# A change to a kernel

A Trainium2 kernel in raw Bass. Each change is traced through the code before it is run; then its result is given, and at the end why.

## The inputs

From the reference program:

~~~python
kernel_name = 'mk_gnn_preln_d1_gnn_r8_f757e2'
_drawn_inputs = setup_inputs
def setup_inputs(seed: int=0):
    np.random.seed(seed)
    _w = jnp.asarray
    def _rec_inputs():
        import jax
        import jax.numpy as jnp
        _gk = jax.random.key(seed)
        x = -0.0005121 + 1.001 * jax.random.normal(jax.random.fold_in(_gk, 1), (6250, 64), jnp.float32)
        src = jax.random.randint(jax.random.fold_in(_gk, 2), (200000,), 0, 6250, jnp.int32)
        dst = jax.random.randint(jax.random.fold_in(_gk, 3), (200000,), 0, 6250, jnp.int32)
        _o = jnp.argsort(dst, stable=True)
        src = src[_o]
        dst = dst[_o]
        node_vec = jax.random.uniform(jax.random.fold_in(_gk, 12), (6250,), jnp.float32, 0.0, 0.999957)
        return (x, src, dst, node_vec)
    x, src, dst, node_vec = _rec_inputs()
    def _L0_gnn_setup():
        import jax, jax.numpy as jnp
        import numpy as np
        N_NODES = 6250
        N_EDGES = 50000
        D_IN = 64
        D_OUT = 64
        G_HID = 128
        F_HID = 64
        HEADS = 4
        NEG_SLOPE = 0.2
        def _lrelu(v):
            return jnp.where(v >= 0, v, NEG_SLOPE * v)
        key = jax.random.key(seed)
        ks = jax.random.split(key, 8)
        x = jax.random.normal(ks[0], (N_NODES, D_IN), dtype=jnp.float32)
        edge_index = jax.random.randint(ks[1], (2, N_EDGES), 0, N_NODES, dtype=jnp.int64)
        pos = jax.random.uniform(ks[2], (N_NODES,), dtype=jnp.float32)
        s = 0.05
        gate_w1 = jax.random.normal(ks[3], (HEADS, F_HID, 2 * D_IN), dtype=jnp.float32) * s
        gate_w2 = jax.random.normal(ks[4], (HEADS, 1, F_HID), dtype=jnp.float32) * s
        msg_w1 = jax.random.normal(ks[5], (HEADS, G_HID, 2 * D_IN), dtype=jnp.float32) * s
        msg_w2 = jax.random.normal(ks[6], (HEADS, D_OUT, G_HID), dtype=jnp.float32) * s
        return {'x': x, 'edge_index': edge_index, 'pos': pos, 'gate_w1': gate_w1, 'gate_w2': gate_w2, 'msg_w1': msg_w1, 'msg_w2': msg_w2}
    _L0_gnn_all = _L0_gnn_setup()
    _L0_gnn_in = {k: v for k, v in _L0_gnn_all.items() if k in ('gate_w1', 'gate_w2', 'msg_w1', 'msg_w2')}
    del _L0_gnn_all
    return {'x': x, 'src': src, 'dst': dst, 'node_vec': node_vec, 'L0_gnn_gate_w1': _L0_gnn_in['gate_w1'], 'L0_gnn_gate_w2': _L0_gnn_in['gate_w2'], 'L0_gnn_msg_w1': _L0_gnn_in['msg_w1'], 'L0_gnn_msg_w2': _L0_gnn_in['msg_w2']}
def setup_inputs(seed=0):
    import zlib
    import numpy as np
    out = dict(_drawn_inputs(seed))
    spreads = {}
    factors = {}
    for name, (base, spread) in spreads.items():
        noise = np.random.default_rng([zlib.crc32(name.encode()), seed]).standard_normal(out[name].shape)
        drawn = base * np.exp(spread * noise) if base else spread * noise
        out[name] = jnp.asarray(drawn.astype(out[name].dtype))
    for name, factor in factors.items():
        out[name] = (out[name] * factor).astype(out[name].dtype)
    return out
~~~

## The kernel

This version passes the check below. Parts that the changes do not touch are left out, as marked.

~~~python
from contextlib import ExitStack
import concourse.bass as bass
from concourse import mybir
F32 = mybir.dt.float32
F16 = mybir.dt.float16
BF16 = mybir.dt.bfloat16
I32 = mybir.dt.int32
ALU = mybir.AluOpType
ACT = mybir.ActivationFunctionType
AX = mybir.AxisListType
RMAX = bass.bass_isa.ReduceOp.max
P = 128
NEG_SLOPE = 0.2
EPS = 1e-5
GROUP = 256
TILES = GROUP // P
SLOTS = 6
BATCH = 8
H_SCALE = 256.0
PAD_KEY = 255
def gnn_preln_kernel(nc, x, src, dst, node_vec, gate_w1, gate_w2, msg_w1, msg_w2, out):
    N, D = x.shape
    E = src.shape[0]
    HEADS, G_HID, _ = msg_w1.shape
    F_HID = gate_w1.shape[1]
    assert D == 64 and G_HID == P and F_HID == 64 and HEADS == 4
    BLOCKS = -(-N // P)
    LAST = N - (BLOCKS - 1) * P
    BUCKETS = BLOCKS + 1
    NJ = -(-E // P)
    NJ += -NJ % (2 * BATCH)
    FULL = E // NJ
    REST = E - FULL * NJ
    GROUPS = (P * NJ + BUCKETS * (GROUP - 1)) // GROUP
    GROUPS += -GROUPS % SLOTS
    BODIES = GROUPS // SLOTS
    T = GROUPS * TILES
    TC = -(-T // P)
    HID_CHUNKS = (HEADS * F_HID + HEADS * G_HID) // P
    PAIRS = HID_CHUNKS // 2
    VALS = HEADS * D
    VROW = VALS + HEADS + 1
    HROW = D + 1
    assert FULL == P - 1 and BUCKETS <= F_HID and D * 2 == P
    key_d = nc.dram_tensor("key_d", [P, T], I32).ap()
    key_flat = key_d.rearrange("p (t o) -> (p t) o", o=1)
    place_d = nc.dram_tensor("place_d", [TC * P, P], BF16).ap()
    place_flat = place_d.rearrange("t p -> (t p)")
    node_d = nc.dram_tensor("node_d", [BUCKETS * P, HROW], F32).ap()
    with ExitStack() as ctx:
        def sb(name, shape, dt):
            return ctx.enter_context(nc.sbuf_tensor(name, shape, dt))
        def ps(name, shape, dt=F32):
            return ctx.enter_context(nc.psum_tensor(name, shape, dt))
        def sem(name):
            return ctx.enter_context(nc.semaphore(name))
# ... lines 57 to 59 left out
        before = sb("before", [P, P], F32)
# ... lines 61 to 65 left out
        xs = sb("xs", [P, BLOCKS, D], F32)
# ... lines 67 to 69 left out
        stat = sb("stat", [P, 6, BLOCKS], F32)
        pos_rows = sb("pos_rows", [64, P], F32)
        w1 = sb("w1", [P, HID_CHUNKS, P], F32)
        w1_hi = sb("w1_hi", [P, HID_CHUNKS, P], F16)
        w1_lo = sb("w1_lo", [P, HID_CHUNKS, P], F16)
        w2 = sb("w2", [P, 2, P], F32)
        w2t = sb("w2t", [P, HEADS, D], F32)
        gw2 = sb("gw2", [P, 2, HEADS], F32)
        gw2s = sb("gw2s", [P, 2, HEADS], F32)
        wmax = sb("wmax", [P, 6], F32)
        wexp = sb("wexp", [P, 3], I32)
# ... lines 81 to 116 left out
        feat = sb("feat", [P, 2, 2, GROUP], F16)
        hidden = sb("hidden", [P, 2, PAIRS, 2, GROUP], F32)
        alpha = sb("alpha", [P, 2, TILES, HEADS], F32)
        expa = sb("expa", [P, 2, TILES, HEADS], F32)
        hid_s = sb("hid_s", [P, PAIRS, 2, GROUP], F32)
        alpha_s = sb("alpha_s", [P, TILES, HEADS], F32)
        beta_s = sb("beta_s", [P, TILES, VALS], F32)
        beta = sb("beta", [P, 2, TILES, VALS], F32)
# ... lines 125 to 128 left out
        ps_a = [ps(f"ps_a{c}", [P, 2, GROUP]) for c in range(PAIRS)]
        ps_x = ps("ps_x", [P, 2, GROUP])
        ps_b = ps("ps_b", [P, TILES, VALS])
        ps_g = ps("ps_g", [P, 512])[:, 0:TILES * HEADS].rearrange("p (t h) -> p t h", h=HEADS)
        ps_s = ps("ps_s", [P, 512])[:, 0:VROW]
        ps_t = ps("ps_t", [P, 8, P], BF16)
        ps_pos = ps_b[:, :, :].rearrange("p t v -> p (t v)")[:, 0:64]
        ps_a_flat = [ps_a[c][:, :, :].rearrange("p a g -> p (a g)") for c in range(PAIRS)]
        ps_w = [ps_a[c][:, 0, :].rearrange("p (a e) -> p a e", a=2) for c in range(PAIRS)]
# ... lines 138 to 146 left out
        s_wt = sem("s_wt")
        s_wmax = sem("s_wmax")
        s_wmaxa = sem("s_wmaxa")
        s_wcopy = sem("s_wcopy")
        s_node = sem("s_node")
# ... lines 152 to 181 left out
        s_hid = sem("s_hid")
        s_gate = sem("s_gate")
        s_hids = sem("s_hids")
        s_alphas = sem("s_alphas")
        s_betas = sem("s_betas")
        s_alpha = sem("s_alpha")
        s_expa = sem("s_expa")
        s_l2 = sem("s_l2")
        s_beta = sem("s_beta")
        s_wgt = sem("s_wgt")
        s_vals = sem("s_vals")
# ... lines 193 to 199 left out
        N_CONST = 11
        N_XIN = 4
        N_WIN = 6
# ... lines 203 to 231 left out
            def load(g, i, u):
                blk = sp.value_load(blk_row[0:1, bass.ds(g, 1)], min_val=0, max_val=BLOCKS)
                if i is not None:
                    sp.wait_ge(s_x, SLOTS * i + u - SLOTS + 1)
                    sp.wait_ge(s_pick, SLOTS * i + u - SLOTS + 1)
                sp.dma_start(hblk[:, u, :], node_d[bass.ds(blk * P, P), 0:D]).then_inc(s_in[u], 16)
                sp.dma_start(place_bc[:, u, :],
                             place_flat[bass.ds(g * GROUP, GROUP)].rearrange("(o n) -> o n", o=1)
                             .to_broadcast([P, GROUP])).then_inc(s_in[u], 16)
# ... lines 241 to 251 left out
        def _(pool):
# ... lines 253 to 270 left out
            pool.memset(rank[:, :], 0.0).then_inc(s_const, 1)
            pool.wait_ge(s_wmax, 1)
            pool.partition_all_reduce(wmax[:, 1:2], wmax[:, 0:1], P, RMAX).then_inc(s_wmaxa, 1)
            pool.wait_ge(s_const, N_CONST)
            pool.wait_ge(s_picked, 1)
            pool.tensor_tensor(rank[:, :], rank[:, :], picked[:, 0, :], ALU.add).then_inc(s_rank, 1)
            pool.wait_ge(s_picked, 2)
            pool.wait_ge(s_rank, 1)
            pool.tensor_tensor(rank[:, :], rank[:, :], picked[:, 1, :], ALU.add).then_inc(s_rank, 1)
            with pool.Fori(1, BUCKETS // 2) as b2:
                for u in range(2):
                    pool.wait_ge(s_picked, b2 * 2 + u + 1)
                    pool.wait_ge(s_rank, b2 * 2 + u)
                    pool.tensor_tensor(rank[:, :], rank[:, :], picked[:, u, :], ALU.add).then_inc(s_rank, 1)
            pool.wait_ge(s_pad, 16)
            def scatter(staged, u):
                pool.wait_ge(s_staged, staged)
                pool.sem_inc(s_seen, 1)
                for k in range(BATCH):
                    pool.indirect_dma_start(
                        out=key_flat, out_offset=bass.IndirectOffsetOnAxis(ap=stage_addr[:, u, k:k + 1], axis=0),
                        in_=stage_key[:, u, k:k + 1], in_offset=None).then_inc(s_scat[u], 16)
# ... lines 293 to 297 left out
            def gather(g, i, u):
                if i is not None:
# ... lines 300 to 302 left out
                    pool.sem_inc(s_seen, 1)
                pool.tensor_copy(idx[:, u, :], sdst[:, bass.ds(g * TILES, TILES)]).then_inc(s_idx, 1)
                pool.wait_ge(s_idx, g + 1)
                pool.sem_inc(s_seen, 1)
# ... lines 307 to 310 left out
            def weigh(g, s):
                pool.wait_ge(s_wgt, g + 1)
                pool.wait_ge(s_beta, g + 1)
                pool.tensor_tensor(vals[:, s, :, 0:VALS].rearrange("p t (h d) -> p t h d", d=D),
                                   beta[:, s, :, :].rearrange("p t (h d) -> p t h d", d=D),
                                   vals[:, s, :, VALS:VALS + HEADS].unsqueeze(3).to_broadcast([P, TILES, HEADS, D]),
                                   ALU.mult).then_inc(s_vals, 1)
            def step(i, u, last=False):
                g = i * SLOTS + u
                if u == 0:
                    if not (isinstance(i, int) and i == 0):
                        gather(g + SLOTS - 1, i, SLOTS - 1)
                elif not last:
                    gather(g + SLOTS - 1, i + 1, u - 1)
                weigh(g, u % 2)
# ... lines 326 to 335 left out
        def _(act):
            act.wait_ge(s_pre, 5)
            for h in range(HEADS):
                act.dma_start(gw2[(h % 2) * F_HID:(h % 2 + 1) * F_HID, h // 2, h:h + 1],
                              gate_w2[h, :, :].rearrange("o f -> f o")).then_inc(s_win, 16)
            act.wait_ge(s_var, 1)
            act.activation(stat[:, 3, :], stat[:, 2, :], ACT.Sqrt).then_inc(s_std, 1)
            act.wait_ge(s_blk, 1)
            act.activation(sign_out[:, :], blk_b[:, :], ACT.Sign, bias=bias[:, 0:1],
                           accum_out=sign_sum[:, 0:1]).then_inc(s_sign, 1)
            with act.Fori(1, BUCKETS) as b:
                act.wait_ge(s_sign, b)
                act.activation(bias[:, :], bias[:, :], ACT.Copy, bias=-1.0).then_inc(s_bias, 1)
                act.wait_ge(s_bias, b)
                act.activation(sign_out[:, :], blk_b[:, :], ACT.Sign, bias=bias[:, 0:1],
                               accum_out=sign_sum[:, bass.ds(b, 1)]).then_inc(s_sign, 1)
            def scaled(g, c):
                act.wait_ge(s_l1, g * PAIRS + c + 1)
                if not (isinstance(g, int) and g < 1):
                    act.wait_ge(s_hid, g * PAIRS + (c - PAIRS + 1))
                act.activation(hid_s[:, c, :, :], ps_a[c][:, :, :], ACT.Copy, scale=NEG_SLOPE).then_inc(s_hids, 1)
            def copy_feat(g, s):
                act.wait_ge(s_x, g + 1)
                act.activation(feat[:, s, :, :], ps_x[:, :, :], ACT.Copy).then_inc(s_feat, 1)
            def step(g, s, left=3):
                early = isinstance(g, int) and g < 2
                if left > 2:
                    copy_feat(g + 2, s)
                if left > 1:
                    for c in range(PAIRS):
                        scaled(g + 1, c)
                act.wait_ge(s_gate, g + 1)
                if not (isinstance(g, int) and g < 1):
                    act.wait_ge(s_alpha, g)
                act.activation(alpha_s[:, :, :], ps_g[:, :, :], ACT.Copy, scale=NEG_SLOPE).then_inc(s_alphas, 1)
                act.wait_ge(s_alpha, g + 1)
                if not early:
                    act.wait_ge(s_wgt, g - 1)
                act.activation(expa[:, s, :, :], alpha[:, s, :, :], ACT.Exp).then_inc(s_expa, 1)
                act.wait_ge(s_l2, g + 1)
                if not (isinstance(g, int) and g < 1):
                    act.wait_ge(s_beta, g)
                act.activation(beta_s[:, :, :], ps_b[:, :, :], ACT.Copy, scale=NEG_SLOPE).then_inc(s_betas, 1)
            copy_feat(0, 0)
            copy_feat(1, 1)
            for c in range(PAIRS):
                scaled(0, c)
            for u in range(SLOTS):
                step(u, u % 2)
            with act.Fori(1, BODIES - 1) as i:
                for u in range(SLOTS):
                    step(i * SLOTS + u, u % 2)
            for u in range(SLOTS):
                step((BODIES - 1) * SLOTS + u, u % 2, left=SLOTS - u)
        @block.vector
        def _(dve):
            chain = [0]
            def link(ins):
                chain[0] += 1
                ins.then_inc(s_v, 1)
                dve.wait_ge(s_v, chain[0])
            dve.memset(src_i[96:P, :], BLOCKS * P).then_inc(s_pre, 1)
            dve.memset(dst_i[96:P, :], 0).then_inc(s_pre, 1)
            dve.memset(xs[:, BLOCKS - 1, :], 0.0).then_inc(s_pre, 1)
            dve.memset(gw2[:, :, :], 0.0)
            dve.memset(pos_rows[:, :], 0.0).then_inc(s_pre, 1)
# ... lines 402 to 419 left out
            link(dve.tensor_reduce(stat[:, 0, :], h32[:, :, :], AX.X, ALU.add))
            dve.tensor_scalar(stat[:, 2, :], stat[:, 0, :], 1.0 / D, EPS, ALU.mult, ALU.add).then_inc(s_var, 1)
            dve.wait_ge(s_std, 1)
            link(dve.reciprocal(stat[:, 4, :], stat[:, 3, :]))
            link(dve.tensor_scalar(stat[:, 5, :], stat[:, 4, :], H_SCALE, None, ALU.mult))
            link(dve.tensor_tensor(xc[:, :, :], xc[:, :, :],
                                   stat[:, 5, :].unsqueeze(2).to_broadcast([P, BLOCKS, D]), ALU.mult))
            link(dve.tensor_scalar(h32[:, :, :], xc[:, :, :], 0.0, None, ALU.max))
            link(dve.tensor_copy(node_h[:, :, 0:D], h32[:, :, :]))
            link(dve.tensor_tensor(node_h[:, :, D:2 * D], h32[:, :, :], node_h[:, :, 0:D], ALU.subtract))
            dve.wait_ge(s_wt, 1)
            dve.tensor_copy(node[:, 0:BLOCKS, D:HROW].rearrange("p b o -> p (b o)"),
                            ps_pos[:, 0:BLOCKS]).then_inc(s_node, 1)
            dve.wait_ge(s_win, 16 * (N_WIN + HEADS))
            link(dve.tensor_reduce(wmax[:, 2:3], w1[:, :, :].rearrange("p c e -> p (c e)"), AX.X, ALU.max))
            link(dve.tensor_reduce(wmax[:, 3:4], w1[:, :, :].rearrange("p c e -> p (c e)"), AX.X, ALU.min))
            link(dve.tensor_scalar(wmax[:, 4:5], wmax[:, 3:4], -1.0, 1e-30, ALU.mult, ALU.max))
            dve.tensor_tensor(wmax[:, 0:1], wmax[:, 2:3], wmax[:, 4:5], ALU.max).then_inc(s_wmax, 1)
            dve.wait_ge(s_wmaxa, 1)
            link(dve.tensor_scalar(wexp[:, 0:1], wmax[:, 1:2].bitcast(I32), 23, None, ALU.logical_shift_right))
            link(dve.tensor_scalar(wexp[:, 1:2], wexp[:, 0:1], -1.0, 264.0, ALU.mult, ALU.add))
            link(dve.tensor_scalar(wexp[:, 2:3], wexp[:, 0:1], -10.0, None, ALU.add))
            link(dve.tensor_scalar(wexp[:, 1:3], wexp[:, 1:3], 23, None, ALU.logical_shift_left))
            scale = wexp[:, 1:2].bitcast(F32)
            unscale = wexp[:, 2:3].bitcast(F32)
            dve.wait_ge(s_wt, 1 + PAIRS)
            for c in range(PAIRS):
                link(dve.tensor_scalar(w1[:, 2 * c:2 * c + 2, :], ps_w[c], scale, None, ALU.mult))
            link(dve.tensor_copy(w1_hi[:, :, :], w1[:, :, :]))
            link(dve.tensor_tensor(w1_lo[:, :, :], w1[:, :, :], w1_hi[:, :, :], ALU.subtract))
            dve.wait_ge(s_wt, 5)
            link(dve.tensor_scalar(w2t[:, :, :], ps_x[:, 0, :].rearrange("p (h d) -> p h d", d=D),
                                   unscale, 1.0 / H_SCALE, ALU.mult, ALU.mult))
            dve.tensor_scalar(gw2s[:, :, :], gw2[:, :, :], unscale, 1.0 / H_SCALE,
                              ALU.mult, ALU.mult).then_inc(s_wcopy, 1)
            dve.wait_ge(s_sign, BUCKETS)
            link(dve.memset(sign_sum[:, BUCKETS:BUCKETS + 1], -float(NJ)))
            link(dve.tensor_tensor(count[:, :], sign_sum[:, 0:BUCKETS], sign_sum[:, 1:BUCKETS + 1], ALU.subtract))
            dve.tensor_scalar(count[:, :], count[:, :], 0.5, None, ALU.mult).then_inc(s_count, 1)
            dve.wait_ge(s_pref, 1)
            link(dve.tensor_scalar(grp_i[:, :], ps_s[:, BUCKETS:2 * BUCKETS], float(GROUP - 1), None, ALU.add))
# ... lines 461 to 497 left out
            def stage(j, u):
                dve.tensor_copy(stage_addr[:, u, :], rank_i[:, bass.ds(j, BATCH)]).then_inc(s_staged, 1)
                dve.tensor_copy(stage_key[:, u, :], dst_i[:, bass.ds(j, BATCH)]).then_inc(s_staged, 1)
# ... lines 501 to 514 left out
            dve.tensor_copy(place_t[:, 8:TC, :], ps_t[:, 0:TC - 8, :]).then_inc(s_ptc, 1)
            def compare(g, i, u):
                dve.wait_ge(s_in[u], (i + 1) * 32)
                if not (isinstance(g, int) and g < 2):
                    dve.wait_ge(s_x, g - 1)
                dve.tensor_scalar(pick[:, u % 2, :], place_bc[:, u, :], iota_col[:, 0:1], None,
                                  ALU.is_equal).then_inc(s_pick, 1)
            def leaky(g, s, c):
                dve.wait_ge(s_hids, g * PAIRS + c + 1)
                dve.tensor_tensor(hidden[:, s, c, :, :], ps_a[c][:, :, :], hid_s[:, c, :, :], ALU.max).then_inc(s_hid, 1)
            def add_up(g, blk):
                dve.wait_ge(s_seg, g + 1)
                if isinstance(g, int) and g < 1:
                    dve.wait_ge(s_clear, 1)
                else:
                    dve.wait_ge(s_acc, g)
                row = acc[:, bass.ds(blk, 1), :].rearrange("p b r -> p (b r)")
                dve.tensor_tensor(row, row, ps_s[:, :], ALU.add).then_inc(s_acc, 1)
            def step(i, u, left=4):
                g = i * SLOTS + u
                s = u % 2
                early = isinstance(g, int) and g < 2
                if not early:
                    blk = dve.value_load(blk_row[0:1, bass.ds(g - 2, 1)], min_val=0, max_val=BLOCKS)
                if left > 3:
                    compare(g + 3, i + (u + 3) // SLOTS, (u + 3) % SLOTS)
                if left > 1:
                    leaky(g + 1, 1 - s, 0)
                if not early:
                    dve.wait_ge(s_seg, g - 1)
                dve.tensor_tensor(leave[:, s, :, :], iota_row[:, :].unsqueeze(1).to_broadcast([P, TILES, P]),
                                  splace[:, bass.ds(g * TILES, TILES)].unsqueeze(2).to_broadcast([P, TILES, P]),
                                  ALU.is_equal).then_inc(s_leave, 1)
                if not early:
                    add_up(g - 2, blk)
                if left > 1:
                    leaky(g + 1, 1 - s, 1)
                    leaky(g + 1, 1 - s, 2)
                dve.wait_ge(s_alphas, g + 1)
                dve.tensor_tensor(alpha[:, s, :, :], ps_g[:, :, :], alpha_s[:, :, :], ALU.max).then_inc(s_alpha, 1)
                dve.wait_ge(s_expa, g + 1)
                dve.tensor_tensor(vals[:, s, :, VALS:VALS + HEADS], expa[:, s, :, :],
                                  rows[:, u, :, D:HROW].to_broadcast([P, TILES, HEADS]),
                                  ALU.mult).then_inc(s_wgt, 1)
                dve.wait_ge(s_betas, g + 1)
                if not early:
                    dve.wait_ge(s_vals, g - 1)
                dve.tensor_tensor(beta[:, s, :, :], ps_b[:, :, :], beta_s[:, :, :], ALU.max).then_inc(s_beta, 1)
            for g in range(3):
                compare(g, 0, g)
            for c in range(PAIRS):
                leaky(0, 0, c)
# ... lines 567 to 575 left out
            dve.wait_ge(s_acc, GROUPS)
# ... lines 577 to 590 left out
            dve.scalar_tensor_tensor(xc[:, :, :].rearrange("p b d -> p (b d)"), xc[:, :, :].rearrange("p b d -> p (b d)"),
                                     1.0 / HEADS, xs[:, :, :].rearrange("p b d -> p (b d)"),
                                     ALU.mult, ALU.add).then_inc(s_final, 1)
        @block.tensor
        def _(pe):
            pe.wait_ge(s_const, N_CONST)
            pe.wait_ge(s_xin, 16 * N_XIN)
            pe.transpose(ps_pos, pos_rows[:, :], ident[0:64, 0:64]).then_inc(s_wt, 1)
            pe.wait_ge(s_win, 16 * (N_WIN + HEADS))
            for c in range(PAIRS):
                for k in range(2):
                    last = pe.transpose(ps_w[c][:, k, :], w1[:, 2 * c + k, :], ident[:, :])
                last.then_inc(s_wt, 1)
            for k in range(2):
                last = pe.transpose(ps_x[:, 0, k * P:(k + 1) * P], w2[:, k, :], ident[:, :])
            last.then_inc(s_wt, 1)
            pe.wait_ge(s_count, 1)
            pe.matmul(ps_s[:, 0:BUCKETS], before[:, :], count[:, :], start=True, stop=True)
            pe.matmul(ps_s[:, BUCKETS:2 * BUCKETS], ones[:, :], count[:, :], start=True, stop=True).then_inc(s_pref, 1)
            pe.wait_ge(s_past, 1)
            pe.wait_ge(s_wcopy, 1)
            for k in range(2):
                last = pe.matmul(ps_a_flat[k][:, 0:GROUPS // 2], real[:, :],
                                 iota_group[:, k * (GROUPS // 2):(k + 1) * (GROUPS // 2)], start=True, stop=True)
            last.then_inc(s_blkp, 1)
            pe.wait_ge(s_place, 2)
            for k in range(8):
                last = pe.transpose(ps_t[:, k, :], splace_b[:, k * P:(k + 1) * P], ident_b[:, :])
            last.then_inc(s_pt, 1)
            pe.wait_ge(s_ptc, 1)
            for k in range(TC - 8):
                last = pe.transpose(ps_t[:, k, :], splace_b[:, (k + 8) * P:(k + 9) * P], ident_b[:, :])
            last.then_inc(s_pt, 1)
            def features(g, i, u):
                pe.wait_ge(s_pick, g + 1)
                pe.wait_ge(s_rows[u], (i + 1) * 32)
                if not (isinstance(g, int) and g < 1):
                    pe.wait_ge(s_feat, g)
                for part in range(2):
                    cols = slice(part * D, (part + 1) * D)
                    pe.matmul(ps_x[0:D, part, :], hblk[:, u, :].bitcast(F16)[:, cols], pick[:, u % 2, :], start=True, stop=True)
                    for t in range(TILES):
                        last = pe.matmul(ps_x[D:P, part, t * P:(t + 1) * P], rows[:, u, t, 0:D].bitcast(F16)[:, cols], ident_h[:, :],
                                         start=True, stop=True)
                last.then_inc(s_x, 1)
            def layer1(g, s):
                pe.wait_ge(s_feat, g + 1)
                for c in range(PAIRS):
                    if not (isinstance(g, int) and g < 1):
                        pe.wait_ge(s_hid, g * PAIRS + (c - PAIRS + 1))
                    for k in range(2):
                        o = ps_a[c][:, k, :]
                        pe.matmul(o, w1_hi[:, 2 * c + k, :], feat[:, s, 0, :], start=True, stop=False)
                        pe.matmul(o, w1_hi[:, 2 * c + k, :], feat[:, s, 1, :], start=False, stop=False)
                        last = pe.matmul(o, w1_lo[:, 2 * c + k, :], feat[:, s, 0, :], start=False, stop=True)
                    last.then_inc(s_l1, 1)
            def layer2(g, s):
                pe.wait_ge(s_hid, g * PAIRS + 1)
                if not (isinstance(g, int) and g < 1):
                    pe.wait_ge(s_alpha, g)
                for t in range(TILES):
                    for k in range(2):
                        last = pe.matmul(ps_g[:, t, :], hidden[:, s, 0, k, t * P:(t + 1) * P], gw2s[:, k, :],
                                         start=(k == 0), stop=(k == 1))
                last.then_inc(s_gate, 1)
                if not (isinstance(g, int) and g < 1):
                    pe.wait_ge(s_beta, g)
                for h in range(HEADS):
                    if h % 2 == 0:
                        pe.wait_ge(s_hid, g * PAIRS + (h // 2 + 2))
                    for t in range(TILES):
                        last = pe.matmul(ps_b[:, t, h * D:(h + 1) * D],
                                         hidden[:, s, 1 + h // 2, h % 2, t * P:(t + 1) * P], w2t[:, h, :],
                                         start=True, stop=True)
                last.then_inc(s_l2, 1)
            def segment(g, s):
                pe.wait_ge(s_leave, g + 1)
                pe.wait_ge(s_vals, g + 1)
                if not (isinstance(g, int) and g < 1):
                    pe.wait_ge(s_acc, g)
                for t in range(TILES):
                    last = pe.matmul(ps_s[:, :], leave[:, s, t, :], vals[:, s, t, :],
                                     start=(t == 0), stop=(t == TILES - 1))
                last.then_inc(s_seg, 1)
            def step(i, u, left=3):
                g = i * SLOTS + u
                if left > 2:
                    features(g + 2, i + (u + 2) // SLOTS, (u + 2) % SLOTS)
                if left > 1:
                    layer1(g + 1, (u + 1) % 2)
                layer2(g, u % 2)
                if not (isinstance(g, int) and g < 1):
                    segment(g - 1, (u - 1) % 2)
            pe.wait_ge(s_wcopy, 1)
            features(0, 0, 0)
            features(1, 0, 1)
# ... lines 687 to 695 left out
_INS = ['x', 'src', 'dst', 'node_vec', 'L0_gnn_gate_w1', 'L0_gnn_gate_w2', 'L0_gnn_msg_w1', 'L0_gnn_msg_w2']
_OUTS = [((6250, 64), 'float32')]
def kernel(**inputs):
# ... lines 699 to 704 left out
    for name in _INS:
        a = _np.ascontiguousarray(inputs[name])
        arrays[f"in_{name}_dram"] = a
        args.append(nc.dram_tensor(f"in_{name}_dram", a.shape, _mybir.dt.from_np(a.dtype), kind="ExternalInput").ap())
    for i, (shape, dtype) in enumerate(_OUTS):
        dt = _mybir.dt.from_np(_np.dtype(dtype))
        args.append(nc.dram_tensor(f"out_{i}_dram", shape, dt, kind="ExternalOutput").ap())
# ... lines 712 to 716 left out
~~~

## The check

Each version is built for the chip and then run in the instruction-level simulator with its race detector on. The run must end, and the outputs must be finite and agree with the reference within bounds. A version can fail by a data race, a semaphore race, a deadlock, NaN or inf, wrong values, a read of memory that it has not written, or a refusal by the build. The simulator fills memory that was never written with NaN and refuses most reads of bytes that still belong to an earlier tile.

## Change 1, to the kernel above

~~~diff
--- before.py
+++ after.py
@@ -16,7 +16,6 @@
 TILES = GROUP // P
 SLOTS = 6
 BATCH = 8
-H_SCALE = 256.0
 PAD_KEY = 255
 def gnn_preln_kernel(nc, x, src, dst, node_vec, gate_w1, gate_w2, msg_w1, msg_w2, out):
     N, D = x.shape
@@ -73,11 +72,19 @@
         w1_hi = sb("w1_hi", [P, HID_CHUNKS, P], F16)
         w1_lo = sb("w1_lo", [P, HID_CHUNKS, P], F16)
         w2 = sb("w2", [P, 2, P], F32)
-        w2t = sb("w2t", [P, HEADS, D], F32)
-        gw2 = sb("gw2", [P, 2, HEADS], F32)
-        gw2s = sb("gw2s", [P, 2, HEADS], F32)
-        wmax = sb("wmax", [P, 6], F32)
-        wexp = sb("wexp", [P, 3], I32)
+        w2t = sb("w2t", [P, VALS + 2 * HEADS], F32)
+        w2_hi = sb("w2_hi", [P, VALS + 2 * HEADS], F16)
+        w2_lo = sb("w2_lo", [P, VALS + 2 * HEADS], F16)
+        lin = sb("lin", [P, VALS + HEADS], F32)
+        lin_hi = sb("lin_hi", [P, VALS + HEADS], F16)
+        lin_lo = sb("lin_lo", [P, VALS + HEADS], F16)
+        w_top = sb("w_top", [P, 3], F32)
+        w_low = sb("w_low", [P, 3], F32)
+        w_abs = sb("w_abs", [P, 3], F32)
+        w_all = sb("w_all", [P, 3], F32)
+        w_exp = sb("w_exp", [P, 3], I32)
+        w_expf = sb("w_expf", [P, 3], F32)
+        power = sb("power", [P, 7], I32)
         acc = sb("acc", [P, BUCKETS, VROW], F32)
         work = acc[:, :, :].rearrange("p b r -> p (b r)")[:, 0:8 * NJ].rearrange("p (k j) -> p k j", j=NJ)
         h32 = work[:, 6:8, :].rearrange("p k j -> p (k j)")[:, 0:BLOCKS * D].rearrange("p (b d) -> p b d", d=D)
@@ -114,25 +121,22 @@
         place_bc = sb("place_bc", [P, SLOTS, GROUP], BF16)
         hblk = sb("hblk", [P, SLOTS, D], F32)
         pick = sb("pick", [P, 2, GROUP], F16)
-        feat = sb("feat", [P, 2, 2, GROUP], F16)
-        hidden = sb("hidden", [P, 2, PAIRS, 2, GROUP], F32)
-        alpha = sb("alpha", [P, 2, TILES, HEADS], F32)
+        feat = sb("feat", [P, 3, 2, GROUP], F16)
+        hid_hi = sb("hid_hi", [P, 2, PAIRS, 2, GROUP], F16)
         expa = sb("expa", [P, 2, TILES, HEADS], F32)
-        hid_s = sb("hid_s", [P, PAIRS, 2, GROUP], F32)
-        alpha_s = sb("alpha_s", [P, TILES, HEADS], F32)
-        beta_s = sb("beta_s", [P, TILES, VALS], F32)
-        beta = sb("beta", [P, 2, TILES, VALS], F32)
+        hid_lo = sb("hid_lo", [P, 2, PAIRS, 2, GROUP], F16)
+        scaled = sb("scaled", [P, TILES, VALS + HEADS], F32)
+        beta = sb("beta", [P, 2, TILES, VALS + HEADS], F32)
         vals = sb("vals", [P, 2, TILES, VROW], F32)
         leave = sb("leave", [P, 2, TILES, P], F32)
         inv = sb("inv", [P, 3, BLOCKS, HEADS], F32)
         empty = sb("empty", [P, BLOCKS], F32)
         ps_a = [ps(f"ps_a{c}", [P, 2, GROUP]) for c in range(PAIRS)]
         ps_x = ps("ps_x", [P, 2, GROUP])
-        ps_b = ps("ps_b", [P, TILES, VALS])
-        ps_g = ps("ps_g", [P, 512])[:, 0:TILES * HEADS].rearrange("p (t h) -> p t h", h=HEADS)
+        ps_b = ps("ps_b", [P, TILES, 512])
         ps_s = ps("ps_s", [P, 512])[:, 0:VROW]
         ps_t = ps("ps_t", [P, 8, P], BF16)
-        ps_pos = ps_b[:, :, :].rearrange("p t v -> p (t v)")[:, 0:64]
+        ps_pos = ps_b[:, 0, 0:64]
         ps_a_flat = [ps_a[c][:, :, :].rearrange("p a g -> p (a g)") for c in range(PAIRS)]
         ps_w = [ps_a[c][:, 0, :].rearrange("p (a e) -> p a e", a=2) for c in range(PAIRS)]
         s_const = sem("s_const")
@@ -148,6 +152,7 @@
         s_wmax = sem("s_wmax")
         s_wmaxa = sem("s_wmaxa")
         s_wcopy = sem("s_wcopy")
+        s_lin = sem("s_lin")
         s_node = sem("s_node")
         s_nout = sem("s_nout")
         s_blk = sem("s_blk")
@@ -180,11 +185,8 @@
         s_feat = sem("s_feat")
         s_l1 = sem("s_l1")
         s_hid = sem("s_hid")
-        s_gate = sem("s_gate")
         s_hids = sem("s_hids")
-        s_alphas = sem("s_alphas")
-        s_betas = sem("s_betas")
-        s_alpha = sem("s_alpha")
+        s_scaled = sem("s_scaled")
         s_expa = sem("s_expa")
         s_l2 = sem("s_l2")
         s_beta = sem("s_beta")
@@ -270,7 +272,7 @@
             pool.tensor_copy(ident_b[:, :], ident[:, :]).then_inc(s_const, 1)
             pool.memset(rank[:, :], 0.0).then_inc(s_const, 1)
             pool.wait_ge(s_wmax, 1)
-            pool.partition_all_reduce(wmax[:, 1:2], wmax[:, 0:1], P, RMAX).then_inc(s_wmaxa, 1)
+            pool.partition_all_reduce(w_all[:, :], w_abs[:, :], P, RMAX).then_inc(s_wmaxa, 1)
             pool.wait_ge(s_const, N_CONST)
             pool.wait_ge(s_picked, 1)
             pool.tensor_tensor(rank[:, :], rank[:, :], picked[:, 0, :], ALU.add).then_inc(s_rank, 1)
@@ -312,7 +314,7 @@
                 pool.wait_ge(s_wgt, g + 1)
                 pool.wait_ge(s_beta, g + 1)
                 pool.tensor_tensor(vals[:, s, :, 0:VALS].rearrange("p t (h d) -> p t h d", d=D),
-                                   beta[:, s, :, :].rearrange("p t (h d) -> p t h d", d=D),
+                                   beta[:, s, :, 0:VALS].rearrange("p t (h d) -> p t h d", d=D),
                                    vals[:, s, :, VALS:VALS + HEADS].unsqueeze(3).to_broadcast([P, TILES, HEADS, D]),
                                    ALU.mult).then_inc(s_vals, 1)
             def step(i, u, last=False):
@@ -336,7 +338,8 @@
         def _(act):
             act.wait_ge(s_pre, 5)
             for h in range(HEADS):
-                act.dma_start(gw2[(h % 2) * F_HID:(h % 2 + 1) * F_HID, h // 2, h:h + 1],
+                act.dma_start(w2t[(h % 2) * F_HID:(h % 2 + 1) * F_HID,
+                                  VALS + h // 2 * HEADS + h:VALS + h // 2 * HEADS + h + 1],
                               gate_w2[h, :, :].rearrange("o f -> f o")).then_inc(s_win, 16)
             act.wait_ge(s_var, 1)
             act.activation(stat[:, 3, :], stat[:, 2, :], ACT.Sqrt).then_inc(s_std, 1)
@@ -349,44 +352,41 @@
                 act.wait_ge(s_bias, b)
                 act.activation(sign_out[:, :], blk_b[:, :], ACT.Sign, bias=bias[:, 0:1],
                                accum_out=sign_sum[:, bass.ds(b, 1)]).then_inc(s_sign, 1)
-            def scaled(g, c):
+            def relu(g, s, c):
                 act.wait_ge(s_l1, g * PAIRS + c + 1)
-                if not (isinstance(g, int) and g < 1):
-                    act.wait_ge(s_hid, g * PAIRS + (c - PAIRS + 1))
-                act.activation(hid_s[:, c, :, :], ps_a[c][:, :, :], ACT.Copy, scale=NEG_SLOPE).then_inc(s_hids, 1)
+                act.activation(hid_hi[:, s, c, :, :], ps_a[c][:, :, :], ACT.Relu).then_inc(s_hids, 1)
             def copy_feat(g, s):
                 act.wait_ge(s_x, g + 1)
                 act.activation(feat[:, s, :, :], ps_x[:, :, :], ACT.Copy).then_inc(s_feat, 1)
-            def step(g, s, left=3):
+            def step(g, u, left=3):
                 early = isinstance(g, int) and g < 2
+                s = u % 2
                 if left > 2:
-                    copy_feat(g + 2, s)
+                    copy_feat(g + 2, (u + 2) % 3)
                 if left > 1:
                     for c in range(PAIRS):
-                        scaled(g + 1, c)
-                act.wait_ge(s_gate, g + 1)
-                if not (isinstance(g, int) and g < 1):
-                    act.wait_ge(s_alpha, g)
-                act.activation(alpha_s[:, :, :], ps_g[:, :, :], ACT.Copy, scale=NEG_SLOPE).then_inc(s_alphas, 1)
-                act.wait_ge(s_alpha, g + 1)
-                if not early:
-                    act.wait_ge(s_wgt, g - 1)
-                act.activation(expa[:, s, :, :], alpha[:, s, :, :], ACT.Exp).then_inc(s_expa, 1)
+                        relu(g + 1, 1 - s, c)
                 act.wait_ge(s_l2, g + 1)
                 if not (isinstance(g, int) and g < 1):
                     act.wait_ge(s_beta, g)
-                act.activation(beta_s[:, :, :], ps_b[:, :, :], ACT.Copy, scale=NEG_SLOPE).then_inc(s_betas, 1)
+                act.activation(scaled[:, :, :], ps_b[:, :, 0:VALS + HEADS], ACT.Copy,
+                               scale=NEG_SLOPE).then_inc(s_scaled, 1)
+                act.wait_ge(s_beta, g + 1)
+                if not early:
+                    act.wait_ge(s_wgt, g - 1)
+                act.activation(expa[:, s, :, :], beta[:, s, :, VALS:VALS + HEADS], ACT.Exp,
+                               scale=power[:, 6:7].bitcast(F32)).then_inc(s_expa, 1)
             copy_feat(0, 0)
             copy_feat(1, 1)
             for c in range(PAIRS):
-                scaled(0, c)
-            for u in range(SLOTS):
-                step(u, u % 2)
+                relu(0, 0, c)
+            for u in range(SLOTS):
+                step(u, u)
             with act.Fori(1, BODIES - 1) as i:
                 for u in range(SLOTS):
-                    step(i * SLOTS + u, u % 2)
-            for u in range(SLOTS):
-                step((BODIES - 1) * SLOTS + u, u % 2, left=SLOTS - u)
+                    step(i * SLOTS + u, u)
+            for u in range(SLOTS):
+                step((BODIES - 1) * SLOTS + u, u, left=SLOTS - u)
         @block.vector
         def _(dve):
             chain = [0]
@@ -397,7 +397,7 @@
             dve.memset(src_i[96:P, :], BLOCKS * P).then_inc(s_pre, 1)
             dve.memset(dst_i[96:P, :], 0).then_inc(s_pre, 1)
             dve.memset(xs[:, BLOCKS - 1, :], 0.0).then_inc(s_pre, 1)
-            dve.memset(gw2[:, :, :], 0.0)
+            dve.memset(w2t[:, VALS:], 0.0)
             dve.memset(pos_rows[:, :], 0.0).then_inc(s_pre, 1)
             dve.memset(skey[:, :], PAD_KEY).then_inc(s_pre, 1)
             dve.memset(ones_b[:, :], 1.0)
@@ -421,37 +421,48 @@
             dve.tensor_scalar(stat[:, 2, :], stat[:, 0, :], 1.0 / D, EPS, ALU.mult, ALU.add).then_inc(s_var, 1)
             dve.wait_ge(s_std, 1)
             link(dve.reciprocal(stat[:, 4, :], stat[:, 3, :]))
-            link(dve.tensor_scalar(stat[:, 5, :], stat[:, 4, :], H_SCALE, None, ALU.mult))
             link(dve.tensor_tensor(xc[:, :, :], xc[:, :, :],
-                                   stat[:, 5, :].unsqueeze(2).to_broadcast([P, BLOCKS, D]), ALU.mult))
+                                   stat[:, 4, :].unsqueeze(2).to_broadcast([P, BLOCKS, D]), ALU.mult))
             link(dve.tensor_scalar(h32[:, :, :], xc[:, :, :], 0.0, None, ALU.max))
             link(dve.tensor_copy(node_h[:, :, 0:D], h32[:, :, :]))
             link(dve.tensor_tensor(node_h[:, :, D:2 * D], h32[:, :, :], node_h[:, :, 0:D], ALU.subtract))
             dve.wait_ge(s_wt, 1)
             dve.tensor_copy(node[:, 0:BLOCKS, D:HROW].rearrange("p b o -> p (b o)"),
                             ps_pos[:, 0:BLOCKS]).then_inc(s_node, 1)
+            dve.wait_ge(s_wt, 2 + PAIRS)
+            link(dve.tensor_copy(w2t[:, 0:VALS], ps_x[:, 0, :]))
             dve.wait_ge(s_win, 16 * (N_WIN + HEADS))
-            link(dve.tensor_reduce(wmax[:, 2:3], w1[:, :, :].rearrange("p c e -> p (c e)"), AX.X, ALU.max))
-            link(dve.tensor_reduce(wmax[:, 3:4], w1[:, :, :].rearrange("p c e -> p (c e)"), AX.X, ALU.min))
-            link(dve.tensor_scalar(wmax[:, 4:5], wmax[:, 3:4], -1.0, 1e-30, ALU.mult, ALU.max))
-            dve.tensor_tensor(wmax[:, 0:1], wmax[:, 2:3], wmax[:, 4:5], ALU.max).then_inc(s_wmax, 1)
+            parts = (w1[:, :, :].rearrange("p c e -> p (c e)"), w2t[:, 0:VALS], w2t[:, VALS:])
+            for k, w in enumerate(parts):
+                dve.tensor_reduce(w_low[:, k:k + 1], w, AX.X, ALU.min)
+                last = dve.tensor_reduce(w_top[:, k:k + 1], w, AX.X, ALU.max)
+            link(last)
+            link(dve.tensor_scalar(w_low[:, :], w_low[:, :], -1.0, 1e-17, ALU.mult, ALU.max))
+            dve.tensor_tensor(w_abs[:, :], w_top[:, :], w_low[:, :], ALU.max).then_inc(s_wmax, 1)
             dve.wait_ge(s_wmaxa, 1)
-            link(dve.tensor_scalar(wexp[:, 0:1], wmax[:, 1:2].bitcast(I32), 23, None, ALU.logical_shift_right))
-            link(dve.tensor_scalar(wexp[:, 1:2], wexp[:, 0:1], -1.0, 264.0, ALU.mult, ALU.add))
-            link(dve.tensor_scalar(wexp[:, 2:3], wexp[:, 0:1], -10.0, None, ALU.add))
-            link(dve.tensor_scalar(wexp[:, 1:3], wexp[:, 1:3], 23, None, ALU.logical_shift_left))
-            scale = wexp[:, 1:2].bitcast(F32)
-            unscale = wexp[:, 2:3].bitcast(F32)
-            dve.wait_ge(s_wt, 1 + PAIRS)
+            link(dve.tensor_scalar(w_exp[:, :], w_all[:, :].bitcast(I32), 23, None, ALU.logical_shift_right))
+            link(dve.tensor_copy(w_expf[:, :], w_exp[:, :]))
+            e1 = w_expf[:, 0:1]
+            dve.tensor_scalar(power[:, 0:1], e1, -1.0, 134.0 + 127, ALU.mult, ALU.add)
+            dve.tensor_scalar(power[:, 1:3], w_expf[:, 1:3], -1.0, 128.0 + 127, ALU.mult, ALU.add)
+            link(dve.tensor_scalar(power[:, 5:7], w_expf[:, 1:3], e1, -(134.0 + 128 - 127), ALU.add, ALU.add))
+            link(dve.tensor_scalar(power[:, 3:5], power[:, 5:7], -1.0, 254.0, ALU.mult, ALU.add))
+            link(dve.tensor_scalar(power[:, :], power[:, :], 23, None, ALU.logical_shift_left))
+            pw = power[:, :].bitcast(F32)
             for c in range(PAIRS):
-                link(dve.tensor_scalar(w1[:, 2 * c:2 * c + 2, :], ps_w[c], scale, None, ALU.mult))
-            link(dve.tensor_copy(w1_hi[:, :, :], w1[:, :, :]))
-            link(dve.tensor_tensor(w1_lo[:, :, :], w1[:, :, :], w1_hi[:, :, :], ALU.subtract))
-            dve.wait_ge(s_wt, 5)
-            link(dve.tensor_scalar(w2t[:, :, :], ps_x[:, 0, :].rearrange("p (h d) -> p h d", d=D),
-                                   unscale, 1.0 / H_SCALE, ALU.mult, ALU.mult))
-            dve.tensor_scalar(gw2s[:, :, :], gw2[:, :, :], unscale, 1.0 / H_SCALE,
-                              ALU.mult, ALU.mult).then_inc(s_wcopy, 1)
+                link(dve.tensor_scalar(w1_hi[:, 2 * c:2 * c + 2, :], ps_w[c], pw[:, 0:1], None, ALU.mult))
+                link(dve.scalar_tensor_tensor(w1_lo[:, 2 * c:2 * c + 2, :], ps_w[c], pw[:, 0:1],
+                                              w1_hi[:, 2 * c:2 * c + 2, :], ALU.mult, ALU.subtract))
+            dve.wait_ge(s_lin, 1)
+            ends = ((0, VALS), (VALS, VALS + HEADS))
+            for k, (a, b) in enumerate(ends):
+                link(dve.tensor_scalar(lin[:, a:b], ps_b[:, 0, a:b], pw[:, 3 + k:4 + k], NEG_SLOPE, ALU.mult, ALU.mult))
+            link(dve.tensor_copy(lin_hi[:, :], lin[:, :]))
+            link(dve.tensor_tensor(lin_lo[:, :], lin[:, :], lin_hi[:, :], ALU.subtract))
+            for k, (a, b) in enumerate(((0, VALS), (VALS, VALS + 2 * HEADS))):
+                link(dve.tensor_scalar(w2t[:, a:b], w2t[:, a:b], pw[:, 1 + k:2 + k], 1.0 - NEG_SLOPE, ALU.mult, ALU.mult))
+            link(dve.tensor_copy(w2_hi[:, :], w2t[:, :]))
+            dve.tensor_tensor(w2_lo[:, :], w2t[:, :], w2_hi[:, :], ALU.subtract).then_inc(s_wcopy, 1)
             dve.wait_ge(s_sign, BUCKETS)
             link(dve.memset(sign_sum[:, BUCKETS:BUCKETS + 1], -float(NJ)))
             link(dve.tensor_tensor(count[:, :], sign_sum[:, 0:BUCKETS], sign_sum[:, 1:BUCKETS + 1], ALU.subtract))
@@ -519,9 +530,11 @@
                     dve.wait_ge(s_x, g - 1)
                 dve.tensor_scalar(pick[:, u % 2, :], place_bc[:, u, :], iota_col[:, 0:1], None,
                                   ALU.is_equal).then_inc(s_pick, 1)
-            def leaky(g, s, c):
+            def relu_low(g, s, c):
                 dve.wait_ge(s_hids, g * PAIRS + c + 1)
-                dve.tensor_tensor(hidden[:, s, c, :, :], ps_a[c][:, :, :], hid_s[:, c, :, :], ALU.max).then_inc(s_hid, 1)
+                dve.scalar_tensor_tensor(hid_lo[:, s, c, :, :].rearrange("p a g -> p (a g)"), ps_a_flat[c], 0.0,
+                                         hid_hi[:, s, c, :, :].rearrange("p a g -> p (a g)"),
+                                         ALU.max, ALU.subtract).then_inc(s_hid, 1)
             def add_up(g, blk):
                 dve.wait_ge(s_seg, g + 1)
                 if isinstance(g, int) and g < 1:
@@ -539,7 +552,7 @@
                 if left > 3:
                     compare(g + 3, i + (u + 3) // SLOTS, (u + 3) % SLOTS)
                 if left > 1:
-                    leaky(g + 1, 1 - s, 0)
+                    relu_low(g + 1, 1 - s, 0)
                 if not early:
                     dve.wait_ge(s_seg, g - 1)
                 dve.tensor_tensor(leave[:, s, :, :], iota_row[:, :].unsqueeze(1).to_broadcast([P, TILES, P]),
@@ -548,22 +561,22 @@
                 if not early:
                     add_up(g - 2, blk)
                 if left > 1:
-                    leaky(g + 1, 1 - s, 1)
-                    leaky(g + 1, 1 - s, 2)
-                dve.wait_ge(s_alphas, g + 1)
-                dve.tensor_tensor(alpha[:, s, :, :], ps_g[:, :, :], alpha_s[:, :, :], ALU.max).then_inc(s_alpha, 1)
+                    relu_low(g + 1, 1 - s, 1)
+                    relu_low(g + 1, 1 - s, 2)
+                dve.wait_ge(s_scaled, g + 1)
+                if not early:
+                    dve.wait_ge(s_vals, g - 1)
+                    dve.wait_ge(s_expa, g - 1)
+                dve.tensor_tensor(beta[:, s, :, :], ps_b[:, :, 0:VALS + HEADS], scaled[:, :, :],
+                                  ALU.max).then_inc(s_beta, 1)
                 dve.wait_ge(s_expa, g + 1)
                 dve.tensor_tensor(vals[:, s, :, VALS:VALS + HEADS], expa[:, s, :, :],
                                   rows[:, u, :, D:HROW].to_broadcast([P, TILES, HEADS]),
                                   ALU.mult).then_inc(s_wgt, 1)
-                dve.wait_ge(s_betas, g + 1)
-                if not early:
-                    dve.wait_ge(s_vals, g - 1)
-                dve.tensor_tensor(beta[:, s, :, :], ps_b[:, :, :], beta_s[:, :, :], ALU.max).then_inc(s_beta, 1)
             for g in range(3):
                 compare(g, 0, g)
             for c in range(PAIRS):
-                leaky(0, 0, c)
+                relu_low(0, 0, c)
             for u in range(SLOTS):
                 step(0, u)
             with dve.Fori(1, BODIES - 1) as i:
@@ -573,6 +586,8 @@
                 step(BODIES - 1, u, left=SLOTS - u)
             for g in range(GROUPS - 2, GROUPS):
                 add_up(g, dve.value_load(blk_row[0:1, g:g + 1], min_val=0, max_val=BLOCKS))
+            mean = stat[:, 0, 0:1]
+            dve.tensor_scalar(mean, power[:, 5:6].bitcast(F32), 1.0 / HEADS, None, ALU.mult)
             dve.wait_ge(s_acc, GROUPS)
             sums = acc[:, 0:BLOCKS, VALS:VALS + HEADS]
             link(dve.tensor_scalar(empty[:, :], acc[:, 0:BLOCKS, VROW - 1:VROW].rearrange("p b o -> p (b o)"),
@@ -589,7 +604,7 @@
                                        acc[:, 0:BLOCKS, (h + 1) * D:(h + 2) * D], ALU.add))
             link(dve.tensor_tensor(xc[:, :, :], acc[:, 0:BLOCKS, 0:D], acc[:, 0:BLOCKS, 2 * D:3 * D], ALU.add))
             dve.scalar_tensor_tensor(xc[:, :, :].rearrange("p b d -> p (b d)"), xc[:, :, :].rearrange("p b d -> p (b d)"),
-                                     1.0 / HEADS, xs[:, :, :].rearrange("p b d -> p (b d)"),
+                                     mean, xs[:, :, :].rearrange("p b d -> p (b d)"),
                                      ALU.mult, ALU.add).then_inc(s_final, 1)
         @block.tensor
         def _(pe):
@@ -604,6 +619,14 @@
             for k in range(2):
                 last = pe.transpose(ps_x[:, 0, k * P:(k + 1) * P], w2[:, k, :], ident[:, :])
             last.then_inc(s_wt, 1)
+            pe.wait_ge(s_wmax, 1)
+            for h in range(HEADS):
+                pe.matmul(ps_b[:, 0, h * D:(h + 1) * D], w1[:, 2 + h, :], w2t[:, h * D:(h + 1) * D],
+                          start=True, stop=True)
+            for k in range(2):
+                last = pe.matmul(ps_b[:, 0, VALS:VALS + HEADS], w1[:, k, :],
+                                 w2t[:, VALS + k * HEADS:VALS + (k + 1) * HEADS], start=(k == 0), stop=(k == 1))
+            last.then_inc(s_lin, 1)
             pe.wait_ge(s_count, 1)
             pe.matmul(ps_s[:, 0:BUCKETS], before[:, :], count[:, :], start=True, stop=True)
             pe.matmul(ps_s[:, BUCKETS:2 * BUCKETS], ones[:, :], count[:, :], start=True, stop=True).then_inc(s_pref, 1)
@@ -633,35 +656,45 @@
                         last = pe.matmul(ps_x[D:P, part, t * P:(t + 1) * P], rows[:, u, t, 0:D].bitcast(F16)[:, cols], ident_h[:, :],
                                          start=True, stop=True)
                 last.then_inc(s_x, 1)
-            def layer1(g, s):
+            def layer1(g, f):
                 pe.wait_ge(s_feat, g + 1)
                 for c in range(PAIRS):
                     if not (isinstance(g, int) and g < 1):
                         pe.wait_ge(s_hid, g * PAIRS + (c - PAIRS + 1))
                     for k in range(2):
                         o = ps_a[c][:, k, :]
-                        pe.matmul(o, w1_hi[:, 2 * c + k, :], feat[:, s, 0, :], start=True, stop=False)
-                        pe.matmul(o, w1_hi[:, 2 * c + k, :], feat[:, s, 1, :], start=False, stop=False)
-                        last = pe.matmul(o, w1_lo[:, 2 * c + k, :], feat[:, s, 0, :], start=False, stop=True)
+                        pe.matmul(o, w1_hi[:, 2 * c + k, :], feat[:, f, 0, :], start=True, stop=False)
+                        pe.matmul(o, w1_hi[:, 2 * c + k, :], feat[:, f, 1, :], start=False, stop=False)
+                        last = pe.matmul(o, w1_lo[:, 2 * c + k, :], feat[:, f, 0, :], start=False, stop=True)
                     last.then_inc(s_l1, 1)
-            def layer2(g, s):
-                pe.wait_ge(s_hid, g * PAIRS + 1)
-                if not (isinstance(g, int) and g < 1):
-                    pe.wait_ge(s_alpha, g)
-                for t in range(TILES):
-                    for k in range(2):
-                        last = pe.matmul(ps_g[:, t, :], hidden[:, s, 0, k, t * P:(t + 1) * P], gw2s[:, k, :],
-                                         start=(k == 0), stop=(k == 1))
-                last.then_inc(s_gate, 1)
+            def split(o, x_hi, x_lo, w, a, b, stop=False):
+                hi, lo = w
+                pe.matmul(o, x_hi, hi[:, a:b], start=False, stop=False, skip_group_check=True)
+                pe.matmul(o, x_hi, lo[:, a:b], start=False, stop=False, skip_group_check=True)
+                return pe.matmul(o, x_lo, hi[:, a:b], start=False, stop=stop, skip_group_check=True)
+            def layer2(g, s, f):
                 if not (isinstance(g, int) and g < 1):
                     pe.wait_ge(s_beta, g)
+                for t in range(TILES):
+                    o = ps_b[:, t, 0:VALS + HEADS]
+                    cols = slice(t * P, (t + 1) * P)
+                    pe.matmul(o, feat[:, f, 0, cols], lin_hi[:, :], start=True, stop=False, skip_group_check=True)
+                    pe.matmul(o, feat[:, f, 0, cols], lin_lo[:, :], start=False, stop=False, skip_group_check=True)
+                    pe.matmul(o, feat[:, f, 1, cols], lin_hi[:, :], start=False, stop=False, skip_group_check=True)
+                pe.wait_ge(s_hid, g * PAIRS + 1)
+                for t in range(TILES):
+                    cols = slice(t * P, (t + 1) * P)
+                    for k in range(2):
+                        split(ps_b[:, t, VALS:VALS + HEADS], hid_hi[:, s, 0, k, cols], hid_lo[:, s, 0, k, cols],
+                              (w2_hi, w2_lo), VALS + k * HEADS, VALS + (k + 1) * HEADS)
                 for h in range(HEADS):
                     if h % 2 == 0:
                         pe.wait_ge(s_hid, g * PAIRS + (h // 2 + 2))
                     for t in range(TILES):
-                        last = pe.matmul(ps_b[:, t, h * D:(h + 1) * D],
-                                         hidden[:, s, 1 + h // 2, h % 2, t * P:(t + 1) * P], w2t[:, h, :],
-                                         start=True, stop=True)
+                        cols = slice(t * P, (t + 1) * P)
+                        last = split(ps_b[:, t, h * D:(h + 1) * D], hid_hi[:, s, 1 + h // 2, h % 2, cols],
+                                     hid_lo[:, s, 1 + h // 2, h % 2, cols], (w2_hi, w2_lo), h * D, (h + 1) * D,
+                                     stop=(h == HEADS - 1))
                 last.then_inc(s_l2, 1)
             def segment(g, s):
                 pe.wait_ge(s_leave, g + 1)
@@ -677,8 +710,8 @@
                 if left > 2:
                     features(g + 2, i + (u + 2) // SLOTS, (u + 2) % SLOTS)
                 if left > 1:
-                    layer1(g + 1, (u + 1) % 2)
-                layer2(g, u % 2)
+                    layer1(g + 1, (u + 1) % 3)
+                layer2(g, u % 2, u % 3)
                 if not (isinstance(g, int) and g < 1):
                     segment(g - 1, (u - 1) % 2)
             pe.wait_ge(s_wcopy, 1)
~~~

### Trace

1. The hunks, in order.
- `H_SCALE` goes.
- `w2t` becomes [128, 264]. `gw2`, `gw2s`, `wmax` and `wexp` go. New: `w2_hi/lo`, `lin`, `lin_hi/lo`, `w_top`, `w_low`, `w_abs`, `w_all`, `w_exp`, `w_expf`, `power`.
- `feat` gets three slots. `hid_hi` and `hid_lo` (F16) replace `hidden` and `hid_s`. `scaled` and a 260-wide `beta` replace `alpha*` and `beta_s`. `ps_b` is [P, 2, 512] and `ps_g` goes.
- Semaphores: `s_lin` and `s_scaled` in; `s_gate`, `s_alphas`, `s_betas`, `s_alpha` out.
- Pool: the all-reduce takes three columns; `weigh` slices `beta`.
- ACT: gate DMAs go into `w2t`; `relu`; one scaled copy; Exp with a pointer scale.
- DVE: weight preparation, `relu_low`, reordered `step`, `mean`.
- PE: products for `lin`, `split`, a new `layer2`, feature slots mod 3.

2. Space. `ps_b` is 2*512*4 = 4096 bytes, two banks. PSUM holds 3 (`ps_a`) + 1 (`ps_x`) + 2 + 1 (`ps_s`) + 1 (`ps_t`, 8*128*2 = 2048 bytes) = 8 banks, exactly full, as before without `ps_g`. SBUF loses 12288 + 6144 bytes for `hidden` and `hid_s` and gains 12288 for `hid_hi/lo`; the other additions are about 5 KiB and `beta_s` leaves, so the total falls.

3. Who writes `w2t` before its reads? `dve.memset(w2t[:, VALS:], 0.0)` precedes the fifth counted `s_pre` memset on DVE, and ACT waits for 5 before the gate DMAs. Head h goes to partitions (h%2)*64 and column 256 + 4*(h//2) + h, so h = 3 lands at 263, the last. Columns 0:256 come from `ps_x` after `s_wt` reaches 2+3 = 5, which is 1 + 3 + 1 increments. PE needs only constants and input DMAs for those. The reduces run after `s_win`, so all 264 columns are written.

4. Is the DVE chain there sound without a link on every reduce? Six reduces precede `link(last)`. They write disjoint columns, and the wait is on the last of them on a FIFO engine; the next tensor_scalar sees all. `power[:, 0:1]` and `power[:, 1:3]` are likewise older than the linked write of 5:7, and the shift comes after another link. Mixed pointer and immediate scalars occur in the old code too, and `w_expf` is F32.

5. Numbers. Weights are 0.05 times normal, so each maximum is near 0.2, biased exponent 124. `power[0]` = 261 - 124 = 137, that is 2^10; `power[1:3]` = 255 - 124 = 131, 2^4; `power[5:7]` = 124 + 124 - 135 = 113, 2^-14; `power[3:5]` = 254 - 113 = 141, 2^14. The scales 2^10 * 2^4 * 2^-14 cancel. Scaled w1 stays under 256 and hidden values are a few thousand, below F16's limit. `lin` has raw entries near 0.15, giving about 500 after 2^14 * 0.2.

6. Is the algebra equal? leaky(x) = 0.2x + 0.8 relu(x). `lin` is w1 (hidden on partitions, unmodified now) times w2t, giving [input, d]; chunks 2+h are the message heads and 0, 1 the gates, with `start=(k == 0)`. It is scaled by `NEG_SLOPE`; w2t by `1.0 - NEG_SLOPE`. The outer leaky is homogeneous, so the common scale survives it; Exp takes `power[6]`, and the final `mean` is `power[5]`/4. Layer norm now gives unscaled h, whose F16 remainder is near 2^-11 times h, with absolute loss about 2^-25. Dropping lo*lo costs about 2^-22.

7. Setup ordering. PE waits `s_wmax` before writing `ps_b`; the `ps_pos` copy is older on DVE than that increment. DVE waits `s_lin` before reading `ps_b` and before rescaling `w2t` in place, so PE has finished with it. `s_wcopy` comes last, and PE waits on it before the first `features` and before reusing `ps_a`. Could PE's wait for `s_wmax` cycle with `s_count`? DVE reaches `s_wmax` without `s_count`, and PE's `s_lin` precedes its `s_count` wait. No cycle.

8. Accumulation in `ps_b`. For tile t the first matmul has `start=True` on columns 0:260 of bank t and sets those bits; the others add with `start=False`. The Trainium skill says `first_mm` clears the whole bank's bits and later matmuls without it add where the bit is set. Tiles sit in separate banks, so t = 1's start does not disturb t = 0. Only the head-3 columns carry `stop`; the skill says the last flag has no effect, and `skip_group_check` is passed. During setup each head's start clears bits only, not finished data.

9. `feat` WAR. `copy_feat(g+2)` overwrites slot (g-1)%3, read by `layer2(g-1)`. Its wait is `s_x` ≥ g+3, from `features(g+2)` in PE step g, issued after `layer2(g-1)`; the skill says matmuls complete in program order. SLOTS = 6 is divisible by 3, so g = 5 uses slot 2 and g = 6 slot 0. Closed.

10. ACT lost its `s_hid` wait. Does `relu(g+1)` overwrite `hid_hi` still being read? Its slot was read by `relu_low(g-1)` and `layer2(g-1)`. `s_l1` for (g+1, c) follows PE's wait for `relu_low(g, c)`, which is later on DVE than `relu_low(g-1, c)`. ACT also waited `s_l2` ≥ g in step g-1. For g+1 = 2 that is `s_l2` ≥ 1, in step 0. `hid_lo` inherits both through `s_hids`. In `ps_a`, ACT, then DVE, then PE are chained by `s_hids` and `s_hid`, so no bank collision.

11. `scaled`, `beta`, `expa`. ACT waits `s_beta` ≥ g before overwriting `scaled`. DVE waits `s_vals` and `s_expa` ≥ g-1 before beta slot g%2, covering Pool's and ACT's reads for g-2. Exp waits `s_beta` ≥ g+1 and `s_wgt` ≥ g-1. The weights in `vals` follow the same `s_vals` wait and the earlier `s_seg` ≥ g-1. PE's `layer2(g)` waits `s_beta` ≥ g, after both readers of `ps_b`.

12. Deadlock, step 0: PE runs features(2), layer1(1), then layer2(0) on relu(0); ACT does relu(1), then scaled(0); DVE does relu_low(1), beta(0); ACT Exp; DVE weights; Pool vals. Middle g: segment(g-1) needs `s_acc` ≥ g-1, from add_up(g-2) in DVE step g, which needs layer1(g+1) and segment(g-2), both earlier on PE. At the last group `left=1` drops the prefetches on ACT, DVE and PE alike. No cycle.

13. Operand legality. `relu_low` and `w1_lo` have one PSUM tensor each; F16 outputs go to SBUF. `w1_lo` passes a [P, 2, 128] pattern to scalar_tensor_tensor, where other uses are flattened. Is that refused? Each operand is contiguous over its two free dims and the shapes agree; the Trainium skill states no such limit. This stays the main build uncertainty, with the pointer scale on Exp, which the skill allows.

14. `mean` reuses `stat[:, 0, 0:1]`, whose layer-norm sum was consumed long before; several links lie between its write and its read. Parts of `gather` are left out and not judged; the order of `s_x` and `s_wgt` production is preserved.

15. Weighing: no unordered pair, cycle or wrong scale was found. The riskiest new access is the `hid_hi` overwrite with ACT's own `s_hid` wait gone; PE's `pe.wait_ge(s_hid, g * PAIRS + (c - PAIRS + 1))` in `layer1` ahead of `s_l1` closes it. What remains is a refusal of some operand form. The forecast is a pass.

Verdict before the run: it passes the check (chance of passing: 79 in 100).

### Result

The version passed the check.

## Why change 1 passed

A near version failed with a data race:

~~~text
PsumBankConflict: PSUM bank conflict (core 0): DVE READ(ps_b) and the earlier Activation READ(ps_b) both use PSUM bank 4, partitions 0-31, and nothing orders them: the earlier instruction is Activation instruction #115 and engine DVE is only synchronized with Activation instructions through #114.
Prior Instruction I-870 : ACT Activation out=[dt.float32@beta_s_set:[[512, 128], [1, 512]]] in=[dt.float32@ps_b_set:[[1024, 128], [512, 2], [1, 256]], 0, 0.2, 0] func=ActivationFunctionType.Copy  update:S[s_betas]++1
[cut]
~~~

From that version to this one (the hunks that bear on the fault; 2 others are left out):

~~~diff
--- before.py
+++ after.py
@@ -137,5 +135,4 @@
         ps_x = ps("ps_x", [P, 2, GROUP])
         ps_b = ps("ps_b", [P, TILES, 512])
-        ps_m, ps_g = ps_b[:, :, 0:VALS], ps_b[:, :, VALS:VALS + HEADS]
         ps_s = ps("ps_s", [P, 512])[:, 0:VROW]
         ps_t = ps("ps_t", [P, 8, P], BF16)
@@ -190,7 +187,5 @@
         s_hid = sem("s_hid")
         s_hids = sem("s_hids")
-        s_alphas = sem("s_alphas")
-        s_betas = sem("s_betas")
-        s_alpha = sem("s_alpha")
+        s_scaled = sem("s_scaled")
         s_expa = sem("s_expa")
         s_l2 = sem("s_l2")
@@ -320,5 +315,5 @@
                 pool.wait_ge(s_beta, g + 1)
                 pool.tensor_tensor(vals[:, s, :, 0:VALS].rearrange("p t (h d) -> p t h d", d=D),
-                                   beta[:, s, :, :].rearrange("p t (h d) -> p t h d", d=D),
+                                   beta[:, s, :, 0:VALS].rearrange("p t (h d) -> p t h d", d=D),
                                    vals[:, s, :, VALS:VALS + HEADS].unsqueeze(3).to_broadcast([P, TILES, HEADS, D]),
                                    ALU.mult).then_inc(s_vals, 1)
@@ -571,10 +564,10 @@
                     relu_low(g + 1, 1 - s, 1)
                     relu_low(g + 1, 1 - s, 2)
-                dve.wait_ge(s_alphas, g + 1)
-                dve.tensor_tensor(alpha[:, s, :, :], ps_g, alpha_s[:, :, :], ALU.max).then_inc(s_alpha, 1)
-                dve.wait_ge(s_betas, g + 1)
+                dve.wait_ge(s_scaled, g + 1)
                 if not early:
                     dve.wait_ge(s_vals, g - 1)
-                dve.tensor_tensor(beta[:, s, :, :], ps_m, beta_s[:, :, :], ALU.max).then_inc(s_beta, 1)
+                    dve.wait_ge(s_expa, g - 1)
+                dve.tensor_tensor(beta[:, s, :, :], ps_b[:, :, 0:VALS + HEADS], scaled[:, :, :],
+                                  ALU.max).then_inc(s_beta, 1)
                 dve.wait_ge(s_expa, g + 1)
                 dve.tensor_tensor(vals[:, s, :, VALS:VALS + HEADS], expa[:, s, :, :],
~~~

The place most easily broken is the pair of PSUM readers on `ps_b`. The gate columns 256:260 share a bank per tile with the message columns 0:256, so ACT's scaled copy and DVE's max both read those banks. The rule is on the PSUM skill page: two engines on one bank × quadrant collide, reads against reads included.

This version has one ACT read and one DVE read per group. ACT's copy of `ps_b[:, :, 0:VALS + HEADS]` increments `s_scaled`; DVE runs `dve.wait_ge(s_scaled, g + 1)` before its max. In the other direction `act.wait_ge(s_beta, g)` and PE's `pe.wait_ge(s_beta, g)` hold the next group back.

The near version split the reads: ACT copied `ps_g` (`s_alphas`), then `ps_m` (`s_betas`). DVE's gate max waited only `dve.wait_ge(s_alphas, g + 1)`, so it could read `ps_b` while ACT's second copy was reading the same bank. The message names that copy (I-870, input count 256, `update:S[s_betas]++1`) and says DVE was synchronized only through the instruction before it. The DVE instruction is not named in full; likely it is the gate max into `alpha`.

On a chip. No chip run of this version is shown, and a pass in the simulator leaves that open.

The trace in hindsight. The forecast was right. Step 11, with step 10's chain for `ps_a`, decided it: `scaled`, `beta` and both `ps_b` readers are ordered. Step 11 lists the buffer waits and says PE waits "after both readers of `ps_b`", but never quotes `dve.wait_ge(s_scaled, g + 1)`, which keeps those two readers apart; step 15 ranked the `hid_hi` overwrite riskier.

Step 10's counts hold. Step 2 undercounts: the other SBUF additions come to 6436 bytes, about 6.3 KiB and not 5, though the total still falls once `beta_s` and the smaller tensors leave. 

The pass settles step 13's doubts for build and simulator: the three-dimensional `scalar_tensor_tensor` and the pointer scale on Exp. Step 14 left `gather` unjudged.

To carry over. When outputs that had separate PSUM tensors are packed into one bank, check every pair of engines that reads or writes that bank, reads against reads included, and find the wait that orders each pair, even where the columns are disjoint.
